# A change to a kernel

A Trainium2 kernel in raw Bass. Each change is traced through the code before it is run; then its result is given, and at the end why.

## The inputs

From the reference program:

~~~python
kernel_name = 'mk_cond_resid_d2_seqx_r4_488e15'
~~~

The reference program's inputs, by name, type and shape:

~~~text
x: float32 [4, 512, 256]
cond_1024: float32 [4, 256]
L0_cond_base_up: float32 [256, 256]
L0_cond_base_down: float32 [256, 256]
L0_cond_ln_gamma: float32 [256]
L0_cond_ln_beta: float32 [256]
L0_cond_W1: float32 [256, 256]
L0_cond_bias1: float32 [256]
L0_cond_W2: float32 [256, 8192]
L0_cond_bias2: float32 [8192]
L1_cond_Wx: float32 [256, 256]
L1_cond_Wh: float32 [256, 256]
L1_cond_b: float32 [256]
~~~

## The kernel

This version passes the check below. Parts that the changes do not touch are left out, as marked.

~~~python
from contextlib import ExitStack
import concourse.bass as bass
from concourse import mybir
F32 = mybir.dt.float32
BF16 = mybir.dt.bfloat16
ALU = mybir.AluOpType
ACT = mybir.ActivationFunctionType
AX = mybir.AxisListType
P = 128
RANK = 8
LN_EPS = 1e-5
TS = 16
PAIR = 2 * TS
NPART = 3
def adaptive_lowrank_then_recurrence(nc, x, cond, base_up, base_down, ln_gamma, ln_beta, W1, bias1, W2,
                                     bias2, Wx, Wh, b_rnn, out):
    B, T, D = x.shape
    K2 = D // P
    NTYPE = 4
    A1, B1, A2, B2 = range(NTYPE)
    Q = B * RANK
# ... lines 22 to 32 stand in the diff
    assert B * PAIR == P
    assert Q == 32 and K2 == 2 and D == 256 and T == 512 and NCH == 4
    with ExitStack() as ctx:
        def sb(name, shape, dt=F32):
            return ctx.enter_context(nc.sbuf_tensor(name, shape, dt))
        def sem(name):
            return ctx.enter_context(nc.semaphore(name))
        bank = [ctx.enter_context(nc.psum_tensor(f"bank{i}", [P, 512], F32)) for i in range(8)]
        cond_sb = sb("cond_sb", [B, D])
        gamma_sb = sb("gamma_sb", [B, D])
# ... lines 43 to 49 stand in the diff
        down_sb = sb("down_sb", [P, K2, D])
        wx_sb = sb("wx_sb", [P, K2, D])
        wh_sb = sb("wh_sb", [P, K2, D])
        b_rows = sb("b_rows", [NPART, D])
        zeros = sb("zeros", [P, P])
        ident = sb("ident", [P, P])
# ... lines 56 to 62 stand in the diff
        std = sb("std", [B, 1])
        rstd = sb("rstd", [B, 1])
        cn = sb("cn", [B, D])
        eps_sb = sb("eps_sb", [B, 1])
        cT = sb("cT", [P, K2, B])
# ... lines 68 to 79 stand in the diff
        xT = sb("xT", [P, K2, B, T])
        u_sb = sb("u_sb", [P, B, P])
        v_sb = sb("v_sb", [Q, 2, B, HQ])
        mid0 = sb("mid0", [P, K2, B, P])
        mid_fill = sb("mid_fill", [P, K2, P])
        x2T = sb("x2T", [P, K2, T * B])
        whp = [sb(f"whp{i}", [P, K2, D], BF16) for i in range(NPART)]
        wxp = [sb(f"wxp{i}", [P, K2, D], BF16) for i in range(NPART)]
        wres = sb("wres", [P, 2, K2, D])
        b_part = sb("b_part", [NPART, 2, D], BF16)
        b_res = sb("b_res", [NPART, 2, D])
        b3 = sb("b3", [NPART, NPART, D])
        b3h = sb("b3h", [P, D], BF16)
        xp = [sb(f"xp{i}", [P, K2, TC], BF16) for i in range(NPART)]
        x_res = sb("x_res", [P, K2, TC])
        h_ring = w2_sb[:, :, A2:].rearrange("p k j n -> p k (j n)")[:, :, 0:RING * W].rearrange(
# ... lines 96 to 99 left out
        y_sb = sb("y_sb", [P, K2, B, PAIR])
        o_sb = sb("o_sb", [P, D])
# ... lines 102 to 105 left out
        ld_gb = sem("ld_gb")
        ld_w1 = sem("ld_w1")
        ld_bias2 = sem("ld_bias2")
# ... lines 109 to 119 stand in the diff
        std_ready = sem("std_ready")
        cn_ready = sem("cn_ready")
        condT_ready = sem("condT_ready")
# ... lines 123 to 127 left out
        tr_ready = sem("tr_ready")
        tr_moved = sem("tr_moved")
        upT_psum = sem("upT_psum")
# ... lines 131 to 136 stand in the diff
        b1T_ready = sem("b1T_ready")
        u_psum = sem("u_psum")
        u_ready = sem("u_ready")
        v_psum = sem("v_psum")
        v_ready = sem("v_ready")
        mid_psum = sem("mid_psum")
        mid_ready = sem("mid_ready")
        up_psum = sem("up_psum")
        x2_first = sem("x2_first")
        x2_rest = sem("x2_rest")
        a2m_ready = sem("a2m_ready")
        b1m_ready = sem("b1m_ready")
        low_psum = sem("low_psum")
        low_moved = sem("low_moved")
        rows_psum = sem("rows_psum")
        rows_moved = sem("rows_moved")
        fmid_psum = sem("fmid_psum")
        fmid_ready = sem("fmid_ready")
        fup_psum = sem("fup_psum")
        x2_fill = sem("x2_fill")
# ... lines 157 to 169 left out
        yT_ready = sem("yT_ready")
        o_ready = sem("o_ready")
# ... lines 172 to 199 stand in the diff
            for pair in range(NPAIR):
                body(pair, pair == 0, pair == NPAIR - 1)
        @block.sync
        def _(sp):
            w2v = W2.rearrange("(k p) (j n) -> k p j n", p=P, j=NTYPE)
            def load_x(n):
# ... lines 206 to 215 stand in the diff
            sp.dma_start(wx_sb[:], Wx.rearrange("(k p) n -> p k n", p=P)).then_inc(ld_rnn, 16)
            sp.dma_start(wh_sb[:], Wh.rearrange("(k p) n -> p k n", p=P)).then_inc(ld_rnn, 16)
# ... lines 218 to 220 left out
            def write_pair(done_pair):
                sp.wait_ge(o_ready, done_pair + 1)
                for b in range(B):
                    sp.dma_start(out[b, bass.ds(done_pair * PAIR, PAIR), :],
                                 o_sb[PAIR * b:PAIR * (b + 1), :]).then_inc(out_done, 16)
            def output(pair, first, last):
                if not first:
                    write_pair(pair - 1)
                if last:
                    write_pair(pair)
            over_pairs(output)
            sp.wait_ge(out_done, 16 * B * NPAIR)
        @block.gpsimd
        def _(pool):
            nc.gpsimd.memset(zeros[:], 0.0).then_inc(pool_step, 1)
            nc.gpsimd.memset(ones[:], 1.0).then_inc(const_ready, 1)
            nc.gpsimd.memset(b3h[:], 0.0).then_inc(pool_step, 1)
            nc.gpsimd.memset(eps_sb[:], LN_EPS).then_inc(const_ready, 1)
            pool.wait_ge(pool_step, 2)
            nc.gpsimd.affine_select(out=ident[:], in_=zeros[:], compare_op=ALU.not_equal, fill=1.0, base=0,
                                    pattern=[[-1, P]], channel_multiplier=1).then_inc(const_ready, 1)
            nc.gpsimd.affine_select(out=sel3[:].rearrange("p q r -> p (q r)"), in_=zeros[:],
                                    compare_op=ALU.not_equal, fill=1.0, base=0,
# ... lines 244 to 251 stand in the diff
                ins.then_inc(pool_step, 1)
                pool.wait_ge(pool_step, count[0])
            def parts(src, dst):
                then_wait(nc.gpsimd.tensor_copy(dst[0][:], src[:]))
                then_wait(nc.gpsimd.tensor_tensor(wres[:, 0], src[:], dst[0][:], ALU.subtract))
                then_wait(nc.gpsimd.tensor_copy(dst[1][:], wres[:, 0]))
                then_wait(nc.gpsimd.tensor_tensor(wres[:, 1], wres[:, 0], dst[1][:], ALU.subtract))
                return nc.gpsimd.tensor_copy(dst[2][:], wres[:, 1])
# ... lines 260 to 267 left out
            row = ident[0:NPART, 0:NPART]
            then_wait(nc.gpsimd.tensor_scalar(b3[:, 0], b_part[:, 0], row[:, 0:1], None, ALU.mult))
            then_wait(nc.gpsimd.tensor_scalar(b3[:, 1], b_part[:, 1], row[:, 1:2], None, ALU.mult))
            then_wait(nc.gpsimd.tensor_scalar(b3[:, 2], b_res[:, 1], row[:, 2:3], None, ALU.mult))
            then_wait(nc.gpsimd.tensor_tensor(b3[:, 0], b3[:, 0], b3[:, 1], ALU.add))
            nc.gpsimd.tensor_tensor(b3h[0:NPART], b3[:, 0], b3[:, 2], ALU.add).then_inc(bp_ready, 1)
            pool.wait_ge(ld_rnn, 32)
# ... lines 275 to 294 stand in the diff
            for m in range(K2):
                nc.scalar.copy(h_start[:, m, 0:B], bank[7][:, B * m:B * (m + 1)]).then_inc(h_ready, 1)
            for k in range(K2):
                act.wait_ge(tr_ready, k + 1)
                nc.scalar.copy(xT[:, k, :, 0:P], bank[6 - k][:].rearrange("p (b t) -> p b t", b=B)).then_inc(
                    tr_moved, 1)
            act.wait_ge(hpre_ready, 1)
            act.wait_ge(ld_w1, 32)
            for m in range(K2):
                nc.scalar.activation(gT[:, m, :], bank[7][:, 32 + B * m:32 + B * (m + 1)], ACT.Gelu,
# ... lines 305 to 316 stand in the diff
                nc.scalar.copy(xp[0][:], x2T[:, :, bass.ds(col0, TC)]).then_inc(xp1_ready, 1)
            def x_part2(tile_no):
                act.wait_ge(xr_ready, tile_no + 1)
                nc.scalar.copy(xp[1][:], x_res[:]).then_inc(xp2_ready, 1)
            act.wait_ge(x2_first, K2)
            x_part1(0)
            x_part2(0)
            def move_rows(done_pair):
                act.wait_ge(yT_ready, K2 * (done_pair + 1))
# ... lines 326 to 337 stand in the diff
                for s in range(PAIR):
                    tile, i = 2 * pair + s // TS, s % TS
                    for m in range(K2):
                        act.wait_ge(z_ready, 2 * PAIR * pair + 2 * s + m + 1)
                        zt = zbank(s // TS, s % 2, m)[:, B * (s % TS // 2):B * (s % TS // 2 + 1)]
                        nc.scalar.activation(h_ring[:, m, slot(pair, s), 0:B], zt, ACT.Tanh).then_inc(h_ready, 1)
                    if not (last and s >= TS):
                        if i == 0:
                            if tile + 1 in REST:
                                act.wait_ge(x2_rest, REST[tile + 1])
                            if (tile + 1) % (P // TS) == 0:
                                act.wait_ge(x2_fill, B * K2 * ((tile + 1) // (P // TS)))
                            if tile > 2:
                                act.wait_ge(y_ready, tile - 2)
                            x_part1((PAIR * pair + TS * (s // TS + 1)) * B)
                        if i == 1:
# ... lines 354 to 362 stand in the diff
            over_pairs(states)
        @block.vector
        def _(dve):
            steps = [0]
            def then_wait(ins):
                steps[0] += 1
                ins.then_inc(dve_step, 1)
# ... lines 370 to 375 left out
            then_wait(nc.vector.tensor_scalar(cn[:], cond_sb[:], mv[:, 0:1], rstd[:], ALU.subtract, ALU.mult))
            dve.wait_ge(ld_gb, 32)
            then_wait(nc.vector.tensor_tensor(cn[:], cn[:], gamma_sb[:], ALU.mult))
            nc.vector.tensor_tensor(cn[:], cn[:], beta_sb[:], ALU.add).then_inc(cn_ready, 1)
            dve.wait_ge(const_ready, 4)
            nc.vector.tensor_reduce(rmask[:], sel3[:].rearrange("p q r -> p r q"), AX.X, ALU.add)
            then_wait(nc.vector.tensor_reduce(bmask[:], sel3[:].rearrange("p (j b) r -> p b j r", b=B), AX.XY,
                                              ALU.add))
            dve.wait_ge(cT_psum, 1)
            nc.vector.tensor_copy(cT[:].rearrange("p k b -> p (k b)"),
# ... lines 386 to 421 stand in the diff
            def x_res1(tile_no, col0):
                dve.wait_ge(xp1_ready, tile_no + 1)
                nc.vector.tensor_tensor(x_res[:], x2T[:, :, bass.ds(col0, TC)], xp[0][:],
                                        ALU.subtract).then_inc(xr_ready, 1)
            def x_part3(tile_no):
                dve.wait_ge(xp2_ready, tile_no + 1)
                nc.vector.tensor_tensor(xp[2][:], x_res[:], xp[1][:], ALU.subtract).then_inc(xp3_ready, 1)
            dve.wait_ge(x2_first, K2)
            x_res1(0, 0)
            x_part3(0)
            def output_sum(p, col0, in_pair):
                if p == 0 and not (isinstance(in_pair, int) and in_pair == 0):
                    dve.wait_ge(yT_ready, K2 * in_pair)
                for k in range(K2):
                    last = nc.vector.tensor_tensor(
                        y_sb[:, k, :, TS * p:TS * (p + 1)],
                        x2T[:, k, bass.ds(col0, TC)].rearrange("p (t b) -> p b t", b=B),
# ... lines 439 to 474 stand in the diff
                    q = s % 2
                    tile, i = 2 * pair + s // TS, s % TS
                    for k in range(K2):
                        dve.wait_ge(h_ready, 2 * PAIR * pair + 2 * s + k + 1)
# ... lines 479 to 481 left out
                    for k in range(K2):
                        dve.wait_ge(r_ready, 2 * PAIR * pair + 2 * s + k + 1)
                        nc.vector.tensor_tensor(l_ring[:, k, q, 0:B], r_ring[:, k, q, 0:B], r_hi[:, k, q, 0:B],
                                                ALU.subtract).then_inc(l_ready, 1)
                    if not (last and s >= TS):
                        if i == 1:
                            x_res1(tile + 1, (PAIR * pair + TS * (s // TS + 1)) * B)
                        if i == 2:
                            x_part3(tile + 1)
                    if s == SUMS and not first:
                        output_sum(1, (PAIR * pair - TS) * B, pair - 1)
                    if s == TS + SUMS:
# ... lines 494 to 505 stand in the diff
            over_pairs(residues)
        @block.tensor
        def _(pe):
            zeros_h = zeros[:].bitcast(BF16)
            pe.wait_ge(pool_step, 1)
            for _ in range(WARM):
                nc.tensor.matmul(bank[0][:, 0:D], zeros_h[:, 0:P], zeros_h[:, 0:D], start=True, stop=True)
            pe.wait_ge(const_ready, 4)
            pe.wait_ge(ld_cond, 16)
            for k in range(K2):
# ... lines 516 to 524 stand in the diff
                for b in range(B):
                    last = nc.tensor.transpose(bank[6 - k][:, P * b:P * (b + 1)], x_sb[:, b, 0, P * k:P * (k + 1)],
                                               ident[:])
                last.then_inc(tr_ready, 1)
            def base_down_product(m, k):
                pe.wait_ge(tr_moved, k + 1)
                nc.tensor.matmul(columns(bank[4 + m][:]), down_sb[:, k, P * m:P * (m + 1)], xT[:, k, :, 0:P],
                                 start=(k == 0), stop=False, skip_group_check=True)
# ... lines 533 to 570 stand in the diff
                last = nc.tensor.transpose(bank[7][:, 16 + B * k:16 + B * (k + 1)], cn[:, P * k:P * (k + 1)],
                                           ident[0:B, 0:B])
            last.then_inc(cT_psum, 1)
            pe.wait_ge(ld_down, 16)
            base_down_product(0, 0)
            pe.wait_ge(ld_w1, 32)
            pe.wait_ge(cT_ready, 1)
            for m in range(K2):
                for k in range(K2):
# ... lines 580 to 628 stand in the diff
                if halves[0] == 0 and pairs[0] == (0, 0):
                    nc.tensor.matmul(zb, b3h[:, P * m:P * (m + 1)], ones[:], start=True, stop=False,
                                     skip_group_check=True)
                for k in halves:
                    for w, v in pairs:
# ... lines 634 to 639 stand in the diff
                    if not (isinstance(done_pair, int) and done_pair == 0):
# ... lines 641 to 688 stand in the diff
                last.then_inc(rows_psum, 1)
            def recurrence(pair, first, last):
                for s in range(PAIR):
                    p, q = s // TS, s % 2
                    tile, i = 2 * pair + p, s % TS
                    col0 = B * (s % TS // 2)
                    done = 2 * PAIR * pair + 2 * s
                    def product(part, k, m, rhs, stop=False):
                        n = B if stop else W
                        return nc.tensor.matmul(zbank(p, q, m)[:, col0:col0 + n], whp[part][:, k, P * m:P * (m + 1)],
                                                rhs[:, 0:n],
                                                start=False, stop=stop, skip_group_check=True)
                    for k in range(K2):
                        pe.wait_ge(h_ready, done + k + 1)
# ... lines 703 to 705 left out
                    pe.wait_ge(r_ready, done + 1)
# ... lines 707 to 709 left out
                    pe.wait_ge(r_ready, done + 2)
                    for part in range(2):
                        product(part, 1, 0, r_hi[:, 1, q, :])
                    pe.wait_ge(l_ready, done + 1)
                    product(0, 0, 0, l_ring[:, 0, q, :])
                    pe.wait_ge(l_ready, done + 2)
                    product(0, 1, 0, l_ring[:, 1, q, :], stop=True).then_inc(z_ready, 1)
                    for part in range(2):
                        product(part, 1, 1, r_hi[:, 1, q, :])
                    product(0, 0, 1, l_ring[:, 0, q, :])
# ... lines 720 to 745 stand in the diff
            pe.wait_ge(wxp_ready, 1)
            pe.wait_ge(bp_ready, 1)
            for arrived, pairs in ((xp1_ready, PAIRS6[0:3]), (xp2_ready, PAIRS6[3:5]), (xp3_ready, PAIRS6[5:6])):
                pe.wait_ge(arrived, 1)
                for q in range(2):
                    for m in range(K2):
                        input_products(0, q, m, range(K2), pairs)
# ... lines 753 to 773 left out
~~~

## The check

Each version is built for the chip and then run in the instruction-level simulator with its race detector on. The run must end, and the outputs must be finite and agree with the reference within bounds. A version can fail by a data race, a semaphore race, a deadlock, NaN or inf, wrong values, a read of memory that it has not written, or a refusal by the build. The simulator fills memory that was never written with NaN and refuses most reads of bytes that still belong to an earlier tile.

## Change 1, to the kernel above

~~~diff
--- before.py
+++ after.py
@@ -22,11 +22,13 @@
     WCOL = D * RANK
     CH = 512
     NCH = WCOL // CH
+    NPC = NCH // 2
     NTT = T // P
     NTILE = T // TS
     NPAIR = NTILE // 2
     RING = 2 * PAIR
     TC = TS * B
+    DC = CH // RANK
     W = 52
     HQ = P // 2
     WARM = 16
@@ -43,7 +45,7 @@
         beta_sb = sb("beta_sb", [B, D])
         w1_sb = sb("w1_sb", [P, K2, D])
         bias1_sb = sb("bias1_sb", [P, K2])
-        bias2_sb = sb("bias2_sb", [NTYPE, WCOL])
+        bias2_sb = sb("bias2_sb", [2 * NTYPE, NPC, CH])
         w2_sb = sb("w2_sb", [P, K2, NTYPE, WCOL])
         x_sb = sb("x_sb", [P, B, NTT, D])
         up_sb = sb("up_sb", [P, K2, D])
@@ -56,7 +58,7 @@
         sel3 = sb("sel3", [P, P // RANK, RANK])
         rmask = sb("rmask", [P, RANK])
         bmask = sb("bmask", [P, B])
-        quadrant = sb("quadrant", [NTYPE, NTYPE, Q])
+        quadrant = sb("quadrant", [2 * NTYPE, 2 * NTYPE, Q])
         ones = sb("ones", [P, TC // 2], BF16)
         stats = sb("stats", [B, 6])
         mv = sb("mv", [B, 2])
@@ -68,12 +70,11 @@
         gT = sb("gT", [P, K2, B])
         gRep = sb("gRep", [P, K2, B, RANK])
         wmul = sb("wmul", [P, 2, CH])
-        fac = sb("fac", [P, D])
+        fac = [sb(f"fac{h}", [P, NPC, 2, DC]) for h in range(2)]
         a2T = sb("a2T", [P, K2, Q])
         b1T = sb("b1T", [P, K2, Q])
-        facm = sb("facm", [P, B, D])
-        b1m = sb("b1m", [Q, B, D])
-        b2s = sb("b2s", [P, D])
+        a2m = sb("a2m", [P, B, D])
+        b1m = sb("b1m", [P, B, D])
         upT = sb("upT", [P, K2, D])
         wd = sb("wd", [P, B, K2, D])
         wu = sb("wu", [P, B, K2, D])
@@ -109,11 +110,12 @@
         ld_x = [sem(f"ld_x{n}") for n in range(NTT)]
         ld_down = sem("ld_down")
         ld_up = sem("ld_up")
-        ld_w2 = [[[sem(f"ld_w2_{h}_{c}_{k}") for k in range(K2)] for c in range(NCH)] for h in range(2)]
+        ld_w2 = [[[sem(f"ld_w2_{h}_{c}_{k}") for k in range(K2)] for c in range(NPC)] for h in range(2)]
         ld_b = sem("ld_b")
         ld_rnn = sem("ld_rnn")
         const_ready = sem("const_ready")
         pool_step = sem("pool_step")
+        zeroed = sem("zeroed")
         dve_step = sem("dve_step")
         quadrant_ready = sem("quadrant_ready")
         var_ready = sem("var_ready")
@@ -131,6 +133,10 @@
         upT_ready = sem("upT_ready")
         w_ready = [sem(f"w_ready{h}") for h in range(2)]
         fac_ready = [sem(f"fac_ready{h}") for h in range(2)]
+        a2_ready = sem("a2_ready")
+        b2_ready = sem("b2_ready")
+        a1_ready = sem("a1_ready")
+        b1_ready = sem("b1_ready")
         a2T_psum = sem("a2T_psum")
         a2T_ready = sem("a2T_ready")
         b1T_psum = sem("b1T_psum")
@@ -172,28 +178,42 @@
         out_done = sem("out_done")
         block = ctx.enter_context(nc.Block())
         HALVES = ((A2, B2), (A1, B1))
+        ROWS0, ROWS1 = slice(0, Q), slice(2 * Q, 3 * Q)
+        ODD0, ODD1 = slice(Q, 2 * Q), slice(3 * Q, 4 * Q)
+        def factor(h, rows):
+            return fac[h][rows].rearrange("p c e n -> p (c e n)")
         def slot(pair, s):
             return (PAIR * pair + s) % RING
         def state_before(pair, s, k):
             return h_start[:, k] if pair == 0 and s == 0 else h_ring[:, k, slot(pair, s - 1)]
         def state_hi_before(pair, s, k):
             return h_start_hi[:, k] if pair == 0 and s == 0 else h_hi[:, k, slot(pair, s - 1)]
-        SUMS, TURN, ROWS, PREFETCH = 3, 4, 5, 8
-        LOW, UNIT, ROWS_STEP = 1, 3, 12
+        SUMS, TURN, ROWS = 3, 4, 5
+        FILL, NJ, TURN_ROWS = 10, 5, 12
+        FIRST_J = 2
         NUNIT = B * (NTT - 1)
-        REST = {2: 2, 4: 5, 6: 6}
-        def unit_of(tile):
-            return 1 + (tile - UNIT) // B, (tile - UNIT) % B
-        def is_unit(tile):
-            return UNIT <= tile < UNIT + NUNIT
+        NMAKE = B * 8
+        NFILL = NMAKE + 4 * (NUNIT - B)
+        MOVE = (4, 5, 8, 9, 10)
+        REST = {2: 2, 4: 4, 6: 6}
+        INPUTS = (11, 11, 0, 11, 10, 9)
+        LOW_DOWN, LOW_UP, MID, UP = range(4)
+        def job(tile, j):
+            n = NJ * tile + j - FIRST_J
+            if not 0 <= n < NFILL:
+                return None
+            if n < NMAKE:
+                b, w = n // 8, n % 8
+                return (LOW_DOWN, LOW_UP, MID, UP)[w // 2], b, w % 2
+            return (MID, UP)[(n - NMAKE) % 4 // 2], B + (n - NMAKE) // 4, (n - NMAKE) % 2
+        def unit_of(u):
+            return 1 + u // B, u % B
+        def last_unit(u):
+            return B * K2 * (u // B + 1)
         def zbank(p, q, m):
             return bank[4 * p + 2 * q + m]
-        def low_out(tile, s):
-            return bank[4 * (1 - tile % 2) + 1 + s % 3][:, P:P + D]
-        def fmid_out(tile, m):
-            return bank[4 * (1 - tile % 2) + 1 + m][:, P:2 * P]
-        def fup_out(tile, n):
-            return bank[4 * (1 - tile % 2) + 3 - 2 * n][:, P:2 * P]
+        def job_out(tile, j):
+            return bank[4 * (1 - tile % 2) + 1 + j % 3][:, P:P + D]
         def rows_out(tile):
             return bank[4 * (1 - tile % 2) + 3][:, 2 * P:4 * P]
         def over_pairs(body):
@@ -206,10 +226,11 @@
                 sp.dma_start(x_sb[:, :, n], x[:, P * n:P * (n + 1)].rearrange("b p d -> p b d")).then_inc(ld_x[n], 16)
             def load_w2(h):
                 j = min(HALVES[h])
-                for c in range(NCH):
+                for c in range(NPC):
                     for k in range(K2):
-                        sp.dma_start(w2_sb[:, k, j:j + 2, CH * c:CH * (c + 1)],
-                                     w2v[k, :, j:j + 2, CH * c:CH * (c + 1)]).then_inc(ld_w2[h][c][k], 16)
+                        sp.dma_start(w2_sb[:, k, j:j + 2, 2 * CH * c:2 * CH * (c + 1)],
+                                     w2v[k, :, j:j + 2, 2 * CH * c:2 * CH * (c + 1)]).then_inc(ld_w2[h][c][k], 16)
+            sp.dma_start(w1_sb[:], W1.rearrange("(k p) n -> p k n", p=P)).then_inc(ld_w1, 16)
             load_x(0)
             sp.dma_start(down_sb[:], base_down.rearrange("(k p) n -> p k n", p=P)).then_inc(ld_down, 16)
             load_w2(0)
@@ -244,8 +265,12 @@
                                     pattern=[[-RANK, P // RANK], [-1, RANK]],
                                     channel_multiplier=1).then_inc(const_ready, 1)
             pool.wait_ge(const_ready, 4)
-            nc.gpsimd.tensor_copy(quadrant[:], ident[0:NTYPE, 0:NTYPE].unsqueeze(2).broadcast_to(
-                [NTYPE, NTYPE, Q])).then_inc(quadrant_ready, 1)
+            nc.gpsimd.tensor_copy(quadrant[:], ident[0:2 * NTYPE, 0:2 * NTYPE].unsqueeze(2).broadcast_to(
+                [2 * NTYPE, 2 * NTYPE, Q])).then_inc(quadrant_ready, 1)
+            for h in range(2):
+                nc.gpsimd.memset(fac[h][:], 0.0).then_inc(zeroed, 1)
+            nc.gpsimd.memset(a2m[:], 0.0).then_inc(zeroed, 1)
+            nc.gpsimd.memset(b1m[:], 0.0).then_inc(zeroed, 1)
             count = [2]
             def then_wait(ins):
                 count[0] += 1
@@ -275,20 +300,24 @@
             parts(wx_sb, wxp).then_inc(wxp_ready, 1)
             pool.wait_ge(wxp_ready, 1)
             parts(wh_sb, whp).then_inc(whp_ready, 1)
-            pool.wait_ge(w_ready[0], NCH)
+            pool.wait_ge(w_ready[0], NPC)
             nc.gpsimd.memset(h_ring[:, :, :, B:W], 0.0).then_inc(pad_ready, 1)
         @block.scalar
         def _(act):
             act.dma_start(cond_sb[:], cond).then_inc(ld_cond, 16)
-            act.dma_start(bias2_sb[:], bias2.rearrange("(j n) -> j n", j=NTYPE)).then_inc(ld_bias2, 16)
-            act.dma_start(w1_sb[:], W1.rearrange("(k p) n -> p k n", p=P)).then_inc(ld_w1, 16)
             act.dma_start(gamma_sb[:], ln_gamma.partition_broadcast(B)).then_inc(ld_gb, 16)
             act.dma_start(beta_sb[:], ln_beta.partition_broadcast(B)).then_inc(ld_gb, 16)
             act.dma_start(bias1_sb[:], bias1.rearrange("(k p) -> p k", p=P),
                           allow_slow_non_contiguous=True).then_inc(ld_w1, 16)
+            for h in range(2):
+                for t in range(2):
+                    j = min(HALVES[h]) + t
+                    act.dma_start(bias2_sb[NTYPE * h + 2 * t:NTYPE * h + 2 * (t + 1)],
+                                  bias2.rearrange("(j c e n) -> j e c n", j=NTYPE, e=2, n=CH)[j]).then_inc(ld_bias2, 16)
             act.wait_ge(const_ready, 4)
             act.wait_ge(var_ready, 1)
             nc.scalar.activation(std[:], mv[:, 1:2], ACT.Sqrt, bias=eps_sb[:]).then_inc(std_ready, 1)
+            nc.scalar.preload_act_table(ACT.Gelu)
             act.dma_start(up_sb[:], base_up.rearrange("(k p) n -> p k n", p=P)).then_inc(ld_up, 16)
             act.dma_start(b_rows[:], b_rnn.partition_broadcast(NPART)).then_inc(ld_b, 16)
             act.wait_ge(condT_ready, 1)
@@ -305,12 +334,19 @@
                                      bias=bias1_sb[:, m:m + 1]).then_inc(g_ready, 1)
             act.wait_ge(upT_psum, 1)
             nc.scalar.copy(upT[:].rearrange("p k n -> p (k n)"), bank[6][:]).then_inc(upT_ready, 1)
+            act.wait_ge(fac_ready[0], NPC)
+            act.wait_ge(zeroed, 4)
+            nc.scalar.copy(fac[0][ROWS1, :, 1], fac[0][ODD1, :, 0]).then_inc(b2_ready, 1)
             act.wait_ge(a2T_psum, 1)
             nc.scalar.copy(a2T[:].rearrange("p k q -> p (k q)"), bank[7][:, 64:64 + K2 * Q]).then_inc(a2T_ready, 1)
+            for b in range(B):
+                nc.scalar.mul(a2m[ROWS1, b], factor(0, ROWS0), bmask[ROWS0, b:b + 1]).then_inc(a2m_ready, 1)
             for m in range(K2):
                 act.wait_ge(mid_psum, m + 1)
                 nc.scalar.activation(mid0[:, m].rearrange("p b t -> p (b t)"), bank[4 + m][:], ACT.Gelu).then_inc(
                     mid_ready, 1)
+            act.wait_ge(fac_ready[1], NPC)
+            nc.scalar.copy(fac[1][ROWS0, :, 1], fac[1][ODD0, :, 0]).then_inc(a1_ready, 1)
             act.wait_ge(b1T_psum, 1)
             nc.scalar.copy(b1T[:].rearrange("p k q -> p (k q)"), bank[7][:, 128:128 + K2 * Q]).then_inc(b1T_ready, 1)
             def x_part1(col0):
@@ -326,12 +362,14 @@
                 if not (isinstance(done_pair, int) and done_pair == 0):
                     act.wait_ge(out_done, 16 * B * done_pair)
                 nc.scalar.copy(o_sb[:], zbank(1, 0, 0)[:, D:2 * D]).then_inc(o_ready, 1)
-            def fill_mid(tile, m):
-                act.wait_ge(fmid_psum, K2 * (tile - UNIT) + m + 1)
-                nc.scalar.activation(mid_fill[:, m], fmid_out(tile, m), ACT.Gelu).then_inc(fmid_ready, 1)
+            def mask_b1(b):
+                nc.scalar.mul(b1m[ROWS0, b], factor(1, ROWS1), bmask[ROWS1, b:b + 1]).then_inc(b1m_ready, 1)
+            def fill_mid(tile, j, u, m):
+                act.wait_ge(fmid_psum, K2 * u + m + 1)
+                nc.scalar.activation(mid_fill[:, m], job_out(tile, j)[:, 0:P], ACT.Gelu).then_inc(fmid_ready, 1)
             def fill_rows(tile):
-                n, b = unit_of(tile + 1)
-                act.wait_ge(rows_psum, tile + 1 - UNIT + 1)
+                n, b = unit_of(tile)
+                act.wait_ge(rows_psum, tile + 1)
                 nc.scalar.copy(xT[:, :, b, P * n:P * (n + 1)],
                                rows_out(tile).rearrange("p (k t) -> p k t", k=K2)).then_inc(rows_moved, 1)
             def states(pair, first, last):
@@ -354,9 +392,11 @@
                             x_part2(tile + 1)
                     if s == ROWS and not first:
                         move_rows(pair - 1)
-                    if is_unit(tile) and i in (2, 3):
-                        fill_mid(tile, i - 2)
-                    if is_unit(tile + 1) and i == ROWS_STEP:
+                    if tile == 0 and 2 <= i < 2 + B:
+                        mask_b1(i - 2)
+                    if i < FILL and i % 2 == 1 and (made := job(tile, i // 2)) and made[0] == MID:
+                        fill_mid(tile, i // 2, made[1], made[2])
+                    if tile < NUNIT and i == TURN_ROWS:
                         fill_rows(tile)
                 if last:
                     move_rows(pair)
@@ -386,36 +426,36 @@
                                   bank[7][:, 16:16 + K2 * B]).then_inc(cT_ready, 1)
             dve.wait_ge(g_ready, 2)
             nc.vector.tensor_copy(gRep[:], gT[:].unsqueeze(3).broadcast_to([P, K2, B, RANK])).then_inc(grep_ready, 1)
-            DC = CH // RANK
             def keep_rank(h, c):
-                rows = slice(Q * min(HALVES[h]), Q * min(HALVES[h]) + 2 * Q)
                 dve.wait_ge(w_ready[h], c + 1)
-                tmp = wmul[rows, c % 2].rearrange("p (d r) -> p d r", r=RANK)
+                tmp = wmul[:, c].rearrange("p (d r) -> p d r", r=RANK)
                 then_wait(nc.vector.tensor_tensor(
-                    tmp, bank[c][rows, :].rearrange("p (d r) -> p d r", r=RANK),
-                    rmask[rows].unsqueeze(1).broadcast_to([2 * Q, DC, RANK]), ALU.mult))
-                nc.vector.tensor_reduce(fac[rows, DC * c:DC * (c + 1)], tmp, AX.X, ALU.add).then_inc(fac_ready[h], 1)
+                    tmp, bank[NPC * h + c][:].rearrange("p (d r) -> p d r", r=RANK),
+                    rmask[:].unsqueeze(1).broadcast_to([P, DC, RANK]), ALU.mult))
+                nc.vector.tensor_reduce(fac[h][:, c, 0], tmp, AX.X, ALU.add).then_inc(fac_ready[h], 1)
                 dve.wait_ge(fac_ready[h], c + 1)
-            for c in range(NCH):
+            dve.wait_ge(zeroed, 4)
+            for c in range(NPC):
                 keep_rank(0, c)
-            keep_rank(1, 0)
+            nc.vector.tensor_copy(fac[0][ROWS0, :, 1], fac[0][ODD0, :, 0]).then_inc(a2_ready, 1)
             dve.wait_ge(u_psum, 1)
-            rows = slice(Q * B2, Q * (B2 + 1))
-            nc.vector.tensor_tensor(u_sb[rows], bank[6][rows, :].rearrange("p (b t) -> p b t", b=B),
-                                    bmask[rows].unsqueeze(2).broadcast_to([Q, B, P]), ALU.mult).then_inc(u_ready, 1)
-            for c in range(1, NCH):
+            nc.vector.tensor_tensor(u_sb[ROWS1], bank[6][ROWS1, :].rearrange("p (b t) -> p b t", b=B),
+                                    bmask[ROWS1].unsqueeze(2).broadcast_to([Q, B, P]), ALU.mult).then_inc(u_ready, 1)
+            for c in range(NPC):
                 keep_rank(1, c)
+            nc.vector.tensor_copy(fac[1][ROWS1, :, 1], fac[1][ODD1, :, 0]).then_inc(b1_ready, 1)
             def mask_v(h):
                 dve.wait_ge(v_psum, h + 1)
                 nc.vector.tensor_tensor(v_sb[:, h],
-                                        bank[6][0:Q, B * HQ * h:B * HQ * (h + 1)].rearrange("p (b t) -> p b t", b=B),
+                                        bank[6 + h][0:Q, 0:B * HQ].rearrange("p (b t) -> p b t", b=B),
                                         bmask[0:Q].unsqueeze(2).broadcast_to([Q, B, HQ]), ALU.mult).then_inc(
                                             v_ready, 1)
             def make_x2(n, t0, t1):
                 return nc.vector.scalar_tensor_tensor(
                     out=x2T[:, n].rearrange("p (t b) -> p b t", b=B)[:, :, t0:t1], in0=xT[:, n, :, t0:t1], scalar=2.0,
                     in1=bank[4 + n][:].rearrange("p (b t) -> p b t", b=B)[:, :, t0:t1], op0=ALU.mult, op1=ALU.add)
-            mask_v(0)
+            for h in range(2):
+                mask_v(h)
             for n in range(K2):
                 dve.wait_ge(up_psum, n + 1)
                 make_x2(n, 0, PAIR).then_inc(x2_first, 1)
@@ -439,36 +479,20 @@
                         h_ring[:, k, slot(in_pair, TS * p):slot(in_pair, TS * p) + TS, 0:B].rearrange("p t b -> p b t"), ALU.add)
                 last.then_inc(y_ready, 1)
             def rest_of_first_quarter(i):
-                if i in (0, 3):
-                    make_x2(i // 3, PAIR, 2 * PAIR).then_inc(x2_rest, 1)
-                if i == 4:
-                    mask_v(1)
-                if 5 <= i < 9:
-                    n, quarter = (i - 5) // 2, 2 + (i - 5) % 2
+                if i in (0, 3, 4, 5, 6, 7):
+                    n, quarter = ((1, 1), (0, 1), (1, 2), (1, 3), (0, 2), (0, 3))[max(0, i - 2)]
                     dve.wait_ge(up_psum, K2 + n + 1)
                     make_x2(n, PAIR * quarter, PAIR * (quarter + 1)).then_inc(x2_rest, 1)
-                if i == 11:
-                    nc.vector.tensor_copy(b2s[Q * A2:Q * (A2 + 1)], fac[Q * B2:Q * (B2 + 1)]).then_inc(a2m_ready, 1)
-                if i >= 12:
-                    b = i - 12
-                    nc.vector.tensor_scalar(facm[Q * A2:Q * (A2 + 1), b], fac[Q * A2:Q * (A2 + 1)],
-                                            bmask[Q * A2:Q * (A2 + 1), b:b + 1], None, ALU.mult).then_inc(a2m_ready, 1)
-            def move_low(which, i):
-                j = i - 3
-                dve.wait_ge(low_psum, B * K2 * which + j + 1)
-                b, k = j // K2, j % K2
-                dst, base = (wd, down_sb) if which == 0 else (wu, upT)
-                nc.vector.tensor_tensor(dst[:, b, k], low_out(LOW + which, j), base[:, k], ALU.add).then_inc(
-                    low_moved, 1)
-            def mask_b1(b):
-                nc.vector.tensor_scalar(b1m[:, b], fac[Q * B1:Q * (B1 + 1)], bmask[Q * B1:Q * (B1 + 1), b:b + 1],
-                                        None, ALU.mult).then_inc(b1m_ready, 1)
-            def fill_x2(tile, n):
-                t, b = unit_of(tile)
-                dve.wait_ge(fup_psum, K2 * (tile - UNIT) + n + 1)
+            def move_low(tile, j, which, b, k):
+                dve.wait_ge(low_psum, 4 * b + 2 * (which - LOW_DOWN) + k + 1)
+                dst, base = (wd, down_sb) if which == LOW_DOWN else (wu, upT)
+                nc.vector.tensor_tensor(dst[:, b, k], job_out(tile, j), base[:, k], ALU.add).then_inc(low_moved, 1)
+            def fill_x2(tile, j, u, n):
+                t, b = unit_of(u)
+                dve.wait_ge(fup_psum, K2 * u + n + 1)
                 nc.vector.scalar_tensor_tensor(
                     out=x2T[:, n].rearrange("p (t b) -> p b t", b=B)[:, b, P * t:P * (t + 1)],
-                    in0=xT[:, n, b, P * t:P * (t + 1)], scalar=2.0, in1=fup_out(tile, n), op0=ALU.mult,
+                    in0=xT[:, n, b, P * t:P * (t + 1)], scalar=2.0, in1=job_out(tile, j)[:, 0:P], op0=ALU.mult,
                     op1=ALU.add).then_inc(x2_fill, 1)
             def residues(pair, first, last):
                 for s in range(PAIR):
@@ -494,12 +518,11 @@
                         output_sum(0, PAIR * pair * B, pair)
                     if tile == 0:
                         rest_of_first_quarter(i)
-                    if tile in (LOW, LOW + 1) and 3 <= i < 11:
-                        move_low(tile - LOW, i)
-                    if tile == LOW and 11 <= i < 15:
-                        mask_b1(i - 11)
-                    if is_unit(tile) and i in (6, 8):
-                        fill_x2(tile, (i - 6) // 2)
+                    if i in MOVE and (made := job(tile, MOVE.index(i))):
+                        if made[0] in (LOW_DOWN, LOW_UP):
+                            move_low(tile, MOVE.index(i), *made)
+                        if made[0] == UP:
+                            fill_x2(tile, MOVE.index(i), made[1], made[2])
                 if last:
                     dve.wait_ge(h_ready, 2 * PAIR * (pair + 1) + 2)
                     output_sum(1, (PAIR * pair + TS) * B, pair)
@@ -516,9 +539,9 @@
                 last = nc.tensor.transpose(bank[7][:, B * k:B * (k + 1)], cond_sb[:, P * k:P * (k + 1)],
                                            ident[0:B, 0:B])
             last.then_inc(condT_ready, 1)
-            def bias_product(c):
-                nc.tensor.matmul(bank[c][:], quadrant[:].rearrange("j i q -> j (i q)"),
-                                 bias2_sb[:, CH * c:CH * (c + 1)], start=True, stop=False, skip_group_check=True)
+            def bias_product(h, c):
+                nc.tensor.matmul(bank[NPC * h + c][:], quadrant[:, NTYPE * h:NTYPE * (h + 1)].rearrange("j i q -> j (i q)"),
+                                 bias2_sb[:, c], start=True, stop=False, skip_group_check=True)
             def columns(ps, b=B):
                 return ps.rearrange("p (b t) -> p b t", b=b)
             def first_transposes(k):
@@ -533,38 +556,37 @@
             def w_products(h, c):
                 for k in range(K2):
                     pe.wait_ge(ld_w2[h][c][k], 16)
-                    for j in HALVES[h]:
-                        last = nc.tensor.matmul(bank[c][Q * j:Q * (j + 1), :],
+                    for g in range(NTYPE):
+                        j, e = HALVES[h][0] + g // 2, 2 * c + g % 2
+                        last = nc.tensor.matmul(bank[NPC * h + c][Q * g:Q * (g + 1), :],
                                                 gRep[:, k].rearrange("p b r -> p (b r)"),
-                                                w2_sb[:, k, j, CH * c:CH * (c + 1)], start=False,
+                                                w2_sb[:, k, j, CH * e:CH * (e + 1)], start=False,
                                                 stop=(k == K2 - 1), skip_group_check=True)
                 last.then_inc(w_ready[h], 1)
-            def factor_transposes(j, h, col0, done):
+            def factor_transposes(h, rows, col0, done):
                 for k in range(K2):
-                    pe.wait_ge(fac_ready[h], NCH // K2 * (k + 1))
                     last = nc.tensor.transpose(bank[7][:, col0 + Q * k:col0 + Q * (k + 1)],
-                                               fac[Q * j:Q * (j + 1), P * k:P * (k + 1)],
-                                               ident[Q * j:Q * (j + 1), Q * j:Q * (j + 1)])
+                                               factor(h, rows)[:, P * k:P * (k + 1)], ident[rows, rows])
                 last.then_inc(done, 1)
             def base_up_product(n, k):
                 nc.tensor.matmul(bank[4 + n][:], upT[:, k, P * n:P * (n + 1)],
                                  mid0[:, k].rearrange("p b t -> p (b t)"), start=(k == 0), stop=False,
                                  skip_group_check=True)
             def v_product(h, k):
-                last = nc.tensor.matmul(columns(bank[6][0:Q, B * HQ * h:B * HQ * (h + 1)]), b1T[:, k],
+                last = nc.tensor.matmul(columns(bank[6 + h][0:Q, 0:B * HQ]), b1T[:, k],
                                         mid0[:, k, :, HQ * h:HQ * (h + 1)], start=(k == 0), stop=(k == K2 - 1))
                 if k == K2 - 1:
                     last.then_inc(v_psum, 1)
             def a1_product(h, n):
                 pe.wait_ge(v_ready, h + 1)
-                nc.tensor.matmul(columns(bank[4 + n][:])[:, :, HQ * h:HQ * (h + 1)], fac[Q * A1:Q * (A1 + 1), P * n:P * (n + 1)],
+                nc.tensor.matmul(columns(bank[4 + n][:])[:, :, HQ * h:HQ * (h + 1)], factor(1, ROWS0)[:, P * n:P * (n + 1)],
                                  v_sb[:, h], start=False, stop=(h == 1), skip_group_check=True).then_inc(up_psum, 1)
             pe.wait_ge(ld_x[0], 16)
             first_transposes(0)
             first_transposes(1)
-            pe.wait_ge(ld_bias2, 16)
+            pe.wait_ge(ld_bias2, 16 * NTYPE)
             pe.wait_ge(quadrant_ready, 1)
-            bias_product(0)
+            bias_product(0, 0)
             pe.wait_ge(cn_ready, 1)
             pe.wait_ge(h_ready, 2)
             for k in range(K2):
@@ -580,49 +602,52 @@
                     last = nc.tensor.matmul(bank[7][:, 32 + B * m:32 + B * (m + 1)], w1_sb[:, k, P * m:P * (m + 1)],
                                             cT[:, k, :], start=(k == 0), stop=(k == K2 - 1))
             last.then_inc(hpre_ready, 1)
-            bias_product(1)
             base_down_product(0, 1)
-            bias_product(2)
+            bias_product(0, 1)
             pe.wait_ge(grep_ready, 1)
             w_products(0, 0)
-            base_down_product(1, 0)
-            w_products(0, 1)
-            bias_product(3)
-            base_down_product(1, 1)
-            w_products(0, 2)
+            for k in range(K2):
+                base_down_product(1, k)
             pe.wait_ge(ld_up, 16)
             for i in range(K2 * K2):
                 last = nc.tensor.transpose(bank[6][:, P * i:P * (i + 1)],
                                            up_sb[:, i % K2, P * (i // K2):P * (i // K2 + 1)], ident[:])
             last.then_inc(upT_psum, 1)
-            w_products(0, 3)
-            w_products(1, 0)
-            factor_transposes(A2, 0, 64, a2T_psum)
+            w_products(0, 1)
+            bias_product(1, 0)
+            bias_product(1, 1)
+            pe.wait_ge(a2_ready, 1)
+            factor_transposes(0, ROWS0, 64, a2T_psum)
             pe.wait_ge(upT_ready, 1)
             pe.wait_ge(a2T_ready, 1)
             for k in range(K2):
-                last = nc.tensor.matmul(columns(bank[6][Q * B2:Q * (B2 + 1), :]), a2T[:, k], xT[:, k, :, 0:P],
+                last = nc.tensor.matmul(columns(bank[6][ROWS1, :]), a2T[:, k], xT[:, k, :, 0:P],
                                         start=(k == 0), stop=(k == K2 - 1))
             last.then_inc(u_psum, 1)
-            w_products(1, 1)
+            pe.wait_ge(b2_ready, 1)
             pe.wait_ge(u_ready, 1)
             for m in range(K2):
-                nc.tensor.matmul(columns(bank[4 + m][:]), fac[Q * B2:Q * (B2 + 1), P * m:P * (m + 1)],
-                                 u_sb[Q * B2:Q * (B2 + 1)], start=False, stop=True, skip_group_check=True).then_inc(
-                                     mid_psum, 1)
-            w_products(1, 2)
+                nc.tensor.matmul(columns(bank[4 + m][:]), factor(0, ROWS1)[:, P * m:P * (m + 1)], u_sb[ROWS1],
+                                 start=False, stop=True, skip_group_check=True).then_inc(mid_psum, 1)
+            w_products(1, 0)
             pe.wait_ge(mid_ready, K2)
             for k in range(K2):
                 base_up_product(0, k)
-            w_products(1, 3)
+            w_products(1, 1)
             for k in range(K2):
                 base_up_product(1, k)
-            factor_transposes(B1, 1, 128, b1T_psum)
+            pe.wait_ge(b1_ready, 1)
+            factor_transposes(1, ROWS1, 128, b1T_psum)
             pe.wait_ge(b1T_ready, 1)
-            for k in range(K2):
-                v_product(0, k)
-            for n in range(K2):
-                a1_product(0, n)
+            for h in range(2):
+                for k in range(K2):
+                    v_product(h, k)
+            pe.wait_ge(a1_ready, 1)
+            for h in range(2):
+                for n in range(K2):
+                    if h == 1:
+                        pe.wait_ge(x2_first, n + 1)
+                    a1_product(h, n)
             PAIRS6 = [(0, 0), (1, 0), (2, 0), (0, 1), (1, 1), (0, 2)]
             def input_products(p, q, m, halves, pairs=PAIRS6):
                 zb = zbank(p, q, m)[:, 0:TC // 2]
@@ -634,6 +659,17 @@
                         rhs = xp[v][:, k].rearrange("p (t q b) -> p t q b", q=2, b=B)[:, :, q, :]
                         nc.tensor.matmul(zb, wxp[w][:, k, P * m:P * (m + 1)], rhs, start=False, stop=False,
                                          skip_group_check=True)
+            def input_product(p, n):
+                q, m, i = n // 26, n // 13 % K2, n % 13
+                zb = zbank(p, q, m)[:, 0:TC // 2]
+                if i == 0:
+                    nc.tensor.matmul(zb, b3h[:, P * m:P * (m + 1)], ones[:], start=True, stop=False,
+                                     skip_group_check=True)
+                else:
+                    k, (w, v) = (i - 1) // 6, PAIRS6[(i - 1) % 6]
+                    rhs = xp[v][:, k].rearrange("p (t q b) -> p t q b", q=2, b=B)[:, :, q, :]
+                    nc.tensor.matmul(zb, wxp[w][:, k, P * m:P * (m + 1)], rhs, start=False, stop=False,
+                                     skip_group_check=True)
             def output_transpose(done_pair, n):
                 if n == 0:
                     pe.wait_ge(y_ready, 2 * done_pair + 2)
@@ -641,48 +677,43 @@
                         pe.wait_ge(o_ready, done_pair)
                 nc.tensor.transpose(zbank(1, 0, 0)[:, D + P * n:D + P * (n + 1)],
                                     y_sb[:, n].rearrange("p b t -> p (b t)"), ident[:]).then_inc(yT_ready, 1)
-            def rest_of_first_quarter(i):
-                if i in (0, 1):
-                    v_product(1, i)
-                if i in (4, 5):
-                    a1_product(1, i - 4)
-            def low_product(which, i):
-                b, k = i // K2, i % K2
-                if which == 0:
-                    pe.wait_ge(a2m_ready, b + 2)
-                    left, right = facm[Q * A2:Q * (A2 + 1), b], b2s[Q * A2:Q * (A2 + 1), :]
+            def low_product(tile, j, e, which, b, k):
+                if which == LOW_DOWN:
+                    pe.wait_ge(a2m_ready, b + 1)
+                    left, right = a2m, fac[0]
                 else:
                     pe.wait_ge(b1m_ready, b + 1)
-                    left, right = b1m[:, b], fac[Q * A1:Q * (A1 + 1), :]
-                if i >= 3:
-                    pe.wait_ge(low_moved, B * K2 * which + i - 2)
-                nc.tensor.matmul(low_out(LOW + which, i), left[:, P * k:P * (k + 1)], right, start=True,
-                                 stop=True).then_inc(low_psum, 1)
-            def unit_product(tile, i):
-                t, b = unit_of(tile)
-                u, n, k = tile - UNIT, i // 2 % K2, i % K2
-                if i == 0:
+                    left, right = b1m, fac[1]
+                ins = nc.tensor.matmul(job_out(tile, j)[:, P * e:P * (e + 1)], left[:, b, P * k:P * (k + 1)],
+                                       right[:, e].rearrange("p e n -> p (e n)"), start=True, stop=True)
+                if e == 1:
+                    ins.then_inc(low_psum, 1)
+            def mid_product(tile, j, k, u, m):
+                t, b = unit_of(u)
+                if k == 0 and m == 0:
                     pe.wait_ge(rows_moved, u + 1)
-                if i == 2 and u > 0:
-                    pe.wait_ge(x2_fill, K2 * u)
-                if i == 4:
+                    if u < B:
+                        pe.wait_ge(low_moved, 4 * b + 2)
+                    else:
+                        pe.wait_ge(x2_fill, K2 * (u - 1))
+                ins = nc.tensor.matmul(job_out(tile, j)[:, 0:P], wd[:, b, k, P * m:P * (m + 1)],
+                                       xT[:, k, b, P * t:P * (t + 1)], start=(k == 0), stop=(k == K2 - 1))
+                if k == K2 - 1:
+                    ins.then_inc(fmid_psum, 1)
+            def up_product(tile, j, k, u, n):
+                b = unit_of(u)[1]
+                if k == 0 and n == 0:
                     pe.wait_ge(fmid_ready, K2 * (u + 1))
-                if i < 4:
-                    ins = nc.tensor.matmul(fmid_out(tile, n), wd[:, b, k, P * n:P * (n + 1)],
-                                           xT[:, k, b, P * t:P * (t + 1)], start=(k == 0), stop=(k == K2 - 1))
-                    if k == K2 - 1:
-                        ins.then_inc(fmid_psum, 1)
-                else:
-                    ins = nc.tensor.matmul(fup_out(tile, n), wu[:, b, k, P * n:P * (n + 1)], mid_fill[:, k],
-                                           start=(k == 0), stop=(k == K2 - 1))
-                    if k == K2 - 1:
-                        ins.then_inc(fup_psum, 1)
+                    if u < B:
+                        pe.wait_ge(low_moved, 4 * (b + 1))
+                ins = nc.tensor.matmul(job_out(tile, j)[:, 0:P], wu[:, b, k, P * n:P * (n + 1)], mid_fill[:, k],
+                                       start=(k == 0), stop=(k == K2 - 1))
+                if k == K2 - 1:
+                    ins.then_inc(fup_psum, 1)
             def turn_rows(tile):
-                n, b = unit_of(tile + 1)
+                n, b = unit_of(tile)
                 if b == 0:
                     pe.wait_ge(ld_x[n], 16)
-                if tile + 1 == UNIT:
-                    pe.wait_ge(low_moved, 2 * B * K2)
                 for k in range(K2):
                     last = nc.tensor.transpose(rows_out(tile)[:, P * k:P * (k + 1)], x_sb[:, b, n, P * k:P * (k + 1)],
                                                ident[:])
@@ -720,26 +751,25 @@
                     product(0, 1, 1, l_ring[:, 1, q, :], stop=True).then_inc(z_ready, 1)
                     if TURN <= s < TURN + K2 and not first:
                         output_transpose(pair - 1, s - TURN)
-                    if tile == 0:
-                        rest_of_first_quarter(i)
-                    if tile in (LOW, LOW + 1) and i < PREFETCH:
-                        low_product(tile - LOW, i)
-                    if is_unit(tile) and i < PREFETCH:
-                        unit_product(tile, i)
-                    if is_unit(tile + 1) and i == ROWS_STEP:
+                    if i < FILL and (made := job(tile, i // 2)):
+                        if made[0] in (LOW_DOWN, LOW_UP):
+                            low_product(tile, i // 2, i % 2, *made)
+                        if made[0] == MID:
+                            mid_product(tile, i // 2, i % 2, made[1], made[2])
+                        if made[0] == UP:
+                            up_product(tile, i // 2, i % 2, made[1], made[2])
+                    if tile < NUNIT and i == TURN_ROWS:
                         turn_rows(tile)
-                    if i >= PREFETCH and not (last and p == 1):
-                        if i == PREFETCH:
+                    if i >= FILL and not (last and p == 1):
+                        if i == FILL:
                             pe.wait_ge(xp3_ready, tile + 2)
                             if p == 0 and not first:
                                 pe.wait_ge(o_ready, pair)
                             if tile == 0:
-                                pe.wait_ge(x2_rest, 4)
-                        e = i - PREFETCH
-                        if i < ROWS_STEP or i > ROWS_STEP + 1:
-                            input_products(1 - p, e // 4, e // 2 % 2, [e % 2])
-                        if i == ROWS_STEP + 1:
-                            input_products(1 - p, 1, 0, range(K2))
+                                pe.wait_ge(x2_rest, 6)
+                        e = i - FILL
+                        for n in range(sum(INPUTS[:e]), sum(INPUTS[:e + 1])):
+                            input_product(1 - p, n)
                 if last:
                     for n in range(K2):
                         output_transpose(pair, n)
~~~

### Trace

1. Hunks in order.
- Constants: NPC=2, DC=64. `bias2_sb` becomes [8,2,512], `quadrant` [8,8,32]. `fac` splits into two [P,2,2,64] tiles; `facm`/`b2s` are replaced by `a2m` and a wider `b1m`, both [P,4,256].
- Semaphores: `ld_w2` is shortened; `zeroed`, `a2_ready`, `b2_ready`, `a1_ready` and `b1_ready` are new.
- Scheduling: `job`, `job_out`, `REST`, `INPUTS`, `MOVE`.
- SP: W1 moves here; W2 is loaded in 1024-column pieces.
- Pool: four zeroing memsets.
- ACT: four bias2 DMAs, a Gelu preload, odd-half copies, `a2m`/`b1m` masks, new `fill_mid`/`fill_rows` places.
- DVE: `keep_rank` over 128 partitions, `mask_v` on banks 6 and 7, reordered x2 pieces, `move_low`/`fill_x2` by job.
- PE: new prologue order, job products, 52 input products spread over steps 10 to 15.

2. Space per partition. `fac` grows 1024 bytes, `b2s` frees 1024, `bias2_sb` falls from 8192 to 4096, `quadrant` grows 512. The total shrinks.

3. Does the bias land in the right rows? HALVES[0]=(2,3), so bias2 row 4h+2t+e holds type j, chunks 2c+e, from `"(j c e n) -> j e c n"`. `quadrant[:, 4h:4h+4]` is a slice of an identity, so output group g gets row 4h+g. `w_products` uses j = HALVES[h][0]+g//2 and e = 2c+g%2, the same chunk. Four DMAs add 64, and PE waits `16 * NTYPE`=64, the full count. `ld_w1` still gets two DMAs before 32. These agree.

4. Column order of `fac`. Group g of bank 2h+c reduces 512 columns to 64 in `fac[h][:, c, 0]`. The odd copy fills `[ROWS, :, 1]` from ODD rows, so flat column 128c+64e+n equals 64(2c+e)+n, the true d. ROWS0 is the first type, ROWS1 (64:96) the second.

5. Are bytes left unwritten, since `low_product` now contracts all 128 partitions? `a2m` is nonzero only in ROWS1 and multiplies `fac[0]`, whose ODD rows hold finite odd chunks at e=0 and zeros at e=1. DVE and ACT both `wait_ge(zeroed, 4)` before writing; four memsets make exactly 4. PE sees them through `a2_ready`. For `b1m` the nonzero rows are ROWS0, meeting A1 in `fac[1][ROWS0]`. No NaN arises.

6. Ordering of the split copies. DVE writes A2's odd half, then `a2_ready`; ACT writes B2's, then `b2_ready`. PE waits `a2_ready` before transposing and `b2_ready` before the mid products. ACT's `a2m` reads A2 after `a2T_psum`, which PE raises only after `a2_ready`. `mask_b1` reads B1 after `b1T_psum`, which follows `b1_ready`. `a1_ready` precedes `a1_product`.

7. Prologue cycle? DVE's u mask needs `u_psum`, which needs `a2T_ready`. ACT copies a2T before waiting `mid_psum`. PE's mid products need `u_ready` and `b2_ready`, both issued earlier on their queues. Only then does ACT wait `fac_ready[1]`, which needs `w_products(1, 0)` and `w_products(1, 1)`. `w_products(1, 0)` sits before PE's wait on `mid_ready`, and that wait depends only on the gelus. No cycle.

8. Prologue PSUM. `v_product(1, k)` starts a group in bank 7 after `b1T_ready`, so ACT's last read of bank 7 is over. `a1_product(1, n)` writes bank 4+n while DVE could still be reading it; `pe.wait_ge(x2_first, n + 1)` closes that. `keep_rank` reads banks 0 to 3, and later input products there follow `b1_ready` on PE.

9. Tile 0: jobs write banks 5 to 7 while DVE still holds x2 sums in banks 4 and 5. job(0,j) starts at j=2: bank 7 (steps 4,5), bank 5 (6,7), bank 6 (8,9). DVE reads bank 5 at i=0, 4, 5 from the list (1,1),(0,1),(1,2),(1,3),(0,2),(0,3). PE at step 6 waits `l_ready` of step 6, which DVE issues after its i=5 piece; the Trainium skill has the VectorE queue strict FIFO. Bank 4, read until i=7, is next written at i=10 after `x2_rest` 6. Closed.

10. `REST[4]=4`, yet quarter 2 needs the fifth increment, (0,2). Can ACT read tile 4 too early? That wait is at tile 3, i=0, after `z_ready` of tile 3; PE passed `x2_rest` 6 in tile 0. The count is loose, but the order stands.

11. Middle tiles. Jobs 0 and 3 share a bank: 0 is written at steps 0,1 and read by DVE at i=4 or ACT at i=1; 3 is written at step 6. Jobs 1 and 4: DVE i=5, rewritten at step 8. Job 2 is read by i=8, then `turn_rows` overwrites its bank at 12. ACT reads those rows at step 12, and inputs reach that bank at n=39, step 14, after `h_ready` of step 13. Bank +1 inputs begin at step 11, after job 3's move at 9; bank +2 at 13, after 10. Job columns 128:384 miss z columns, which end by 80.

12. Counts. Low order per b is DOWN0, DOWN1, UP0, UP1, matching `4 * b + 2 * (which - LOW_DOWN) + k + 1`. MID waits `low_moved` 4b+2, UP 4(b+1). Unit u's rows are turned in tile u: u=0 runs in tile 1, u=4 (n=32) in tile 6, u=10 in tile 11, u=11 (n=60) in tile 12, all later. The last job, n=63, is tile 13, j=0. `x2_fill` 8 is due at tile 7 i=0; n=31 moves in tile 6 at i=9.

13. Step-level cycle? UP0 at step 2j waits `fmid_ready` from ACT's step 2j-1, whose matmul PE issued at 2j-1. A MID1 at j=4 is drained by ACT at i=9, before the next tile's step 0. `mid_fill` is rewritten only after `fmid_psum` of the next unit, behind the earlier up products; the Trainium skill has matmuls complete in program order.

14. Inputs: INPUTS sums to 52 = 4 banks × 13, bias with start first. Step 10 waits `xp3_ready` tile+2; ACT rewrites `xp` only after `z_ready` of the next tile's step 0, behind all reads.

15. `h_ring` padding overwrites the A2/B2 half of `w2_sb` after `w_ready[0]`=2, which now covers every product of that half.

16. Nothing found fails. The riskiest access is job j=3 of tile 0 writing bank 5 over live x2 sums, closed by the step-6 wait on `l_ready` (`done + 2`). Residual doubt is `preload_act_table` and a [P,1] operand in `nc.scalar.mul`; the Trainium skill does not say how the builder takes those calls. The forecast is a pass.

Verdict before the run: it passes the check (chance of passing: 82 in 100).

### Result

The version passed the check. It also gave the right result on a Trainium2 chip.

## Why change 1 passed

A near version failed with a data race:

~~~text
PsumBankConflict: PSUM bank conflict (core 0): DVE READ(bank6) and the earlier PE WRITE(bank6) both use PSUM bank 6, partitions 0-31, and nothing orders them: the earlier instruction is PE instruction #92 and engine DVE is only synchronized with PE instructions through #90.
Prior Instruction I-7136 :  PE Matmult out=[dt.float32@bank6_set+256:[[512, 32], [1, 256]]] in=[dt.float32@mid0_set+576:[[1024, 128], [128, 4], [1, 64]], dt.float32@b1T_set+32:[[64, 128], [1, 32]]] start_tensor_calc=False stop_tensor_calc=True tile_size=(128, 32) tile_position=(0, 0)  update:S[v_psum]++1
[cut]
~~~

From that version to this one (the hunks that bear on the fault; 3 others are left out):

~~~diff
--- before.py
+++ after.py
@@ -448,5 +448,5 @@
                 dve.wait_ge(v_psum, h + 1)
                 nc.vector.tensor_tensor(v_sb[:, h],
-                                        bank[6][0:Q, B * HQ * h:B * HQ * (h + 1)].rearrange("p (b t) -> p b t", b=B),
+                                        bank[6 + h][0:Q, 0:B * HQ].rearrange("p (b t) -> p b t", b=B),
                                         bmask[0:Q].unsqueeze(2).broadcast_to([Q, B, HQ]), ALU.mult).then_inc(
                                             v_ready, 1)
@@ -575,5 +574,5 @@
                                  skip_group_check=True)
             def v_product(h, k):
-                last = nc.tensor.matmul(columns(bank[6][0:Q, B * HQ * h:B * HQ * (h + 1)]), b1T[:, k],
+                last = nc.tensor.matmul(columns(bank[6 + h][0:Q, 0:B * HQ]), b1T[:, k],
                                         mid0[:, k, :, HQ * h:HQ * (h + 1)], start=(k == 0), stop=(k == K2 - 1))
                 if k == K2 - 1:
@@ -647,4 +646,6 @@
             for h in range(2):
                 for n in range(K2):
+                    if h == 1:
+                        pe.wait_ge(x2_first, n + 1)
                     a1_product(h, n)
             PAIRS6 = [(0, 0), (1, 0), (2, 0), (0, 1), (1, 1), (0, 2)]
~~~

The place that could most easily break is the v product. PE now issues `v_product(h, k)` for both halves in a row, with no wait between them, while DVE's `mask_v(0)` waits only `v_psum` 1. In this version the halves use `bank[6 + h][0:Q, 0:B * HQ]`, so DVE reads bank 6 while PE writes bank 7.

The near version put both halves in bank 6, at columns `B * HQ * h`. Its message names that pair: PE instruction #92 writes `bank6_set+256` from `mid0_set+576` (512 + 64, so k = 1, h = 1) and updates `v_psum`. DVE is synchronized only through #90, likely the last product of h = 0, so its read was likely `mask_v(0)`. Disjoint columns do not help: the Trainium skill's PSUM page has two engines collide by bank and 32-partition quadrant, and both accesses are on partitions 0-31.

In the passing kernel before the change, the second half ran later, at steps 0 and 1 of tile 0. That `rest_of_first_quarter` placement is removed here.

The near version also lacks `pe.wait_ge(x2_first, n + 1)` before `a1_product(1, n)`. DVE could then still be reading bank 4+n for `make_x2`; its run stopped at bank 6 and does not show this.

The trace in hindsight. The forecast was right. Step 8 came nearest: it checked that ACT had finished with bank 7, and that `x2_first` guards banks 4 and 5. It did not ask about `mask_v(0)` reading bank 6 while `v_product(1, k)` runs; step 1 only lists "`mask_v` on banks 6 and 7". Step 16's choice of bank 5 was a sound check, but not the near version's failure.

Recounted and correct: 64 for `ld_bias2`, 52 input products, n=63 in tile 13 at j=0, and step 10's need for a fifth `x2_rest`, covered by PE's wait for 6. Step 15 rests partly on the left-out end of the `h_ring` view. The pass settles step 16's doubt about `preload_act_table` and the `nc.scalar.mul` operand.

To carry over. When a change issues two PSUM products back to back that used to be separated, check whether another engine reads the first while the second is written. Compare bank and 32-partition quadrant, not columns.
